# A change to a kernel

A Trainium2 kernel in raw Bass for eight cores. Each change is traced through the code before it is run; then its result is given, and at the end why.

## The inputs

From the reference program:

~~~python
kernel_name = 'mk_prb_d1_jaxref_1024_2b498a'
def setup_inputs(seed: int = 0):
    np.random.seed(seed)
    _w = jnp.asarray
    def _L0_attn_setup():
        import jax, jax.numpy as jnp
        import numpy as np
        B, S, D_IN, D_OUT = (4, 2048, 1024, 1024)
        key = jax.random.key(seed)
        ks = jax.random.split(key, 7)
        return {'X': jax.random.normal(ks[0], (B, S, D_IN), dtype=jnp.float32), 'Wq': jax.random.normal(ks[1], (D_IN, D_OUT), dtype=jnp.float32) * (1.0 / np.sqrt(D_IN)), 'bq': jax.random.normal(ks[2], (D_OUT,), dtype=jnp.float32) * 0.02, 'Wk': jax.random.normal(ks[3], (D_IN, D_OUT), dtype=jnp.float32) * (1.0 / np.sqrt(D_IN)), 'bk': jax.random.normal(ks[4], (D_OUT,), dtype=jnp.float32) * 0.02, 'Wv': jax.random.normal(ks[5], (D_IN, D_OUT), dtype=jnp.float32) * (1.0 / np.sqrt(D_IN)), 'bv': jax.random.normal(ks[6], (D_OUT,), dtype=jnp.float32) * 0.02}
    _L0_attn_in = _L0_attn_setup()
    def _L0_ffn_setup():
        import jax, jax.numpy as jnp
        import numpy as np
        EMB = 1024
        FF = 4 * EMB
        def _ternary(w):
            scale = jnp.maximum(jnp.mean(jnp.abs(w)), 1e-08)
            w_t = jnp.clip(jnp.round(w / scale), -1.0, 1.0)
            return w + jax.lax.stop_gradient(w_t - w)
        key = jax.random.key(seed)
        kx, k1, k2, kb1, kb2 = jax.random.split(key, 5)
        x = jax.random.normal(kx, (4, 2048, EMB), dtype=jnp.float32)
        lim1 = 1.0 / np.sqrt(EMB)
        lim2 = 1.0 / np.sqrt(FF)
        W1 = jax.random.uniform(k1, (FF, EMB), jnp.float32, -lim1, lim1)
        b1 = jax.random.uniform(kb1, (FF,), jnp.float32, -lim1, lim1)
        W2 = jax.random.uniform(k2, (EMB, FF), jnp.float32, -lim2, lim2)
        b2 = jax.random.uniform(kb2, (EMB,), jnp.float32, -lim2, lim2)
        return {'x': x, 'W1': W1, 'b1': b1, 'W2': W2, 'b2': b2}
    _L0_ffn_in = _L0_ffn_setup()
    _d = {
        "L0_attn_X": _L0_attn_in["X"],
        "L0_attn_Wq": _L0_attn_in["Wq"],
        "L0_attn_bq": _L0_attn_in["bq"],
        "L0_attn_Wk": _L0_attn_in["Wk"],
        "L0_attn_bk": _L0_attn_in["bk"],
        "L0_attn_Wv": _L0_attn_in["Wv"],
        "L0_attn_bv": _L0_attn_in["bv"],
        "L0_ffn_W1": _L0_ffn_in["W1"],
        "L0_ffn_b1": _L0_ffn_in["b1"],
        "L0_ffn_W2": _L0_ffn_in["W2"],
        "L0_ffn_b2": _L0_ffn_in["b2"],
    }
    _x0 = _d["L0_attn_X"]
    _d["L0_attn_X"] = jax.random.normal(jax.random.fold_in(jax.random.key(seed), 1), (16, 4096, 1024), dtype=_x0.dtype)
    del _x0
    return _d
~~~

## The kernel

This version passes the check below. Lines that stand in the diff are not repeated here, as marked.

~~~python
import numpy as np
import ml_dtypes
from contextlib import ExitStack
import concourse.bass as bass
import concourse.mybir as mybir
from concourse.bass_utils import run_bass_kernel_spmd
F32 = mybir.dt.float32
BF16 = mybir.dt.bfloat16
FP8 = mybir.dt.float8e4
AF = mybir.ActivationFunctionType
ALU = mybir.AluOpType
AX = mybir.AxisListType
D = 1024
FF = 4096
NJ = 8
NFT = 32
INV = 1.0 / 32.0
G = 8
NZ = 10
class Steps:
    def __init__(self, eng, sem):
        self.eng = eng
        self.sem = sem
        self.n = 0
    def mark(self, ins):
        ins.then_inc(self.sem, 1)
        self.n += 1
    def settle(self):
        self.eng.wait_ge(self.sem, self.n)
def build_program(nc, B, SEQ):
    NG = B * G
    NT = 4 * NG
    ROWS = B * SEQ
    assert SEQ == G * 512 and B == 2
    x_h = nc.dram_tensor("x", [ROWS, D], F32, kind="ExternalInput")
    wqt_h = nc.dram_tensor("wqt", [D, D], F32, kind="ExternalInput")
    wkt_h = nc.dram_tensor("wkt", [D, D], F32, kind="ExternalInput")
    wv_h = nc.dram_tensor("wv", [D, D], F32, kind="ExternalInput")
    w1t_h = nc.dram_tensor("w1t", [D, FF], F32, kind="ExternalInput")
    w2t_h = nc.dram_tensor("w2t", [FF, D], F32, kind="ExternalInput")
    bq_h = nc.dram_tensor("bq_l", [128, 8], F32, kind="ExternalInput")
    bk_h = nc.dram_tensor("bk_l", [128, 8], F32, kind="ExternalInput")
    b1_h = nc.dram_tensor("b1_l", [128, 32], F32, kind="ExternalInput")
    bv_h = nc.dram_tensor("bv_r", [1, D], F32, kind="ExternalInput")
    b2_h = nc.dram_tensor("b2_r", [1, D], F32, kind="ExternalInput")
    id_h = nc.dram_tensor("ident", [128, 128], BF16, kind="ExternalInput")
    tril_h = nc.dram_tensor("trilw", [128, 512], BF16, kind="ExternalInput")
    nmi_h = nc.dram_tensor("nm_init", [128, 32 * NZ], F32, kind="ExternalInput")
    zi_h = nc.dram_tensor("z_init", [128, 32 * NZ], F32, kind="ExternalInput")
    out_h = nc.dram_tensor("out", [ROWS, D], F32, kind="ExternalOutput")
    xs_h = nc.dram_tensor("xs", [G * 128, 4096], BF16, kind="Internal")
    ctx = ExitStack()
    def sb(name, shape, dt):
        return ctx.enter_context(nc.sbuf_tensor(name, shape, dt))
    def sem(name):
        return ctx.enter_context(nc.semaphore(name))
    xnt = sb("xnt", [128, G * 4096], BF16)
    w1s = sb("w1s", [128, NJ * FF], FP8)
    w2s = sb("w2s", [128, NFT * D], FP8)
    r1 = sb("r1", [128, 16384], BF16)
    r2 = sb("r2", [128, 9216], F32)
    r3 = sb("r3", [128, 2048], F32)
    b1l = sb("b1l", [128, 32], F32)
    bql = sb("bql", [128, 8], F32)
    bkl = sb("bkl", [128, 8], F32)
    bqb = sb("bqb", [128, 8], BF16)
    csb = sb("csb", [128, 8], F32)
    kap = sb("kap", [128, 1], F32)
    ident = sb("ident_sb", [128, 128], BF16)
    bst = sb("bst", [128, 4 * 12], F32)
    mv = sb("mv", [128, 4 * 2], F32)
    vpe = sb("vpe", [128, 4], F32)
    lnv = sb("lnv", [128, 4], F32)
    rstd = sb("rstd", [128, 4], F32)
    dd = sb("dd", [128, NT], F32)
    rr = sb("rr", [128, NT], F32)
    mrow = sb("mrow", [128, 32], F32)
    zrow = sb("zrow", [128, 32], F32)
    rz = sb("rz", [128, 32], F32)
    thr = sb("thr", [128, 4], F32)
    acc = sb("acc", [128, 64], F32)
    csum = sb("csum", [128, 2], F32)
    ones = sb("ones_sb", [128, 128], F32)
# ... lines 84 to 89 stand in the diff
    xld = r2[:, 0:4096]
    xnb = r2[:, 4096:6144].bitcast(BF16)
    stg = r2[:, 6144:9216]
    xo = r2[:, 0:5120]
    wv = r2[:, 5120:9216].bitcast(BF16)
    wbk = r3[:, 0:1024]
    trilw = r3[:, 1024:1280].bitcast(BF16)
    nm = r3[:, 1280:1280 + 32 * NZ]
    zc = r3[:, 1600:1600 + 32 * NZ]
    bvb = r3[:, 0:1024]
    b2b = r3[:, 1024:2048]
    ps = ctx.enter_context(nc.psum_tensor("ps", [128, 8 * 512], F32))
    def bank(b, w=512):
        return ps[:, b * 512:b * 512 + w]
# ... lines 104 to 112 stand in the diff
    d_wv = sem("d_wv")
    d_bb = sem("d_bb")
    d_xr = [sem(f"d_xr{i}") for i in range(8)]
    d_xo = [sem(f"d_xo{i}") for i in range(5)]
    d_out = [sem(f"d_out{i}") for i in range(5)]
    pe_t = sem("pe_t")
    pe_b = sem("pe_b")
    pe_a = sem("pe_a")
    pe_c = sem("pe_c")
    pe_q = sem("pe_q")
    pe_s = sem("pe_s")
    pe_r = sem("pe_r")
    pe_h = sem("pe_h")
# ... lines 126 to 131 stand in the diff
    a_q = sem("a_q")
    a_e = sem("a_e")
    a_abs = sem("a_abs")
    a_f = sem("a_f")
    a_h = sem("a_h")
    v_own = sem("v_own")
    v_bk = sem("v_bk")
    v_var = sem("v_var")
# ... lines 140 to 146 stand in the diff
    v_thr = sem("v_thr")
    v_w = sem("v_w")
    v_m = sem("v_m")
# ... lines 150 to 165 stand in the diff
            return w1t_h.ap()[j * 128:(j + 1) * 128, q * 1024:(q + 1) * 1024]
        return w2t_h.ap()[(k - 32) * 128:(k - 31) * 128, :]
    def w_dst(k):
# ... lines 169 to 200 stand in the diff
            sp.dma_start(xo[:, (k % 5) * 1024:(k % 5 + 1) * 1024], x_rows(q)).then_inc(d_xo[k % 5], 16)
        for k in range(5):
            load_xo(k)
        sp.wait_ge(v_fin, 2)
        sp.dma_start(bvb, bv_h.ap().to_broadcast([128, D])).then_inc(d_bb, 16)
        sp.dma_start(b2b, b2_h.ap().to_broadcast([128, D])).then_inc(d_bb, 16)
        for k in range(NT):
            q = 4 * order[k // 4] + k % 4
            sp.wait_ge(v_o, 2 * k + 2)
            sp.dma_start(out_h.ap()[q * 128:(q + 1) * 128, :], xo[:, (k % 5) * 1024:(k % 5 + 1) * 1024]
                         ).then_inc(d_out[k % 5], 16)
            if k % 4 == 3 and k // 4 < G:
                m = k // 4
                sp.wait_ge(pe_o, 2 * k + 2)
                sp.wait_ge(d_xs, 16 * G)
                sp.dma_start(xnt[:, m * 4096:(m + 1) * 4096], xs_h.ap()[m * 128:(m + 1) * 128, :]).then_inc(d_xr[m], 16)
            if k + 5 < NT:
                sp.wait_ge(d_out[k % 5], 16 * (k // 5 + 1))
                load_xo(k + 5)
# ... lines 220 to 243 stand in the diff
        for k in range(NT):
            gp.wait_ge(d_xo[k % 5], 16 * (k // 5 + 1))
            xt = xo[:, (k % 5) * 1024:(k % 5 + 1) * 1024]
            gp.tensor_tensor(xt, xt, b2b, ALU.add).then_inc(p_add, 1)
    def vector_prog(v):
# ... lines 249 to 258 stand in the diff
            own.settle()
            v.tensor_scalar(vpe[:], mv[:].rearrange("p (i k) -> p i k", k=2)[:, :, 1], 1e-5, None, ALU.add
                            ).then_inc(v_var, 1)
        def norm(n):
            v.wait_ge(a_rs, n + 1)
# ... lines 264 to 284 stand in the diff
                v.wait_ge(pe_t, q + 1)
                v.tensor_copy(slot[:, :, i * 128:(i + 1) * 128],
                              bank16(4 + q % 2).rearrange("p (j c) -> p j c", j=NJ)).then_inc(v_xt, 1)
        def term(n, m):
            b, g = divmod(n, G)
            c, qp = divmod(m - tb(n), 4)
            tile = 4 * g + qp
            w = 512 if c < g else (qp + 1) * 128
            src = bank(m % 4, w)
# ... lines 294 to 333 stand in the diff
            own.settle()
            own.mark(v.tensor_reduce(mrow[:], nm3, axis=AX.X, op=ALU.min))
            own.settle()
            v.tensor_tensor(nm3, nm3, mrow[:].unsqueeze(2).to_broadcast([128, 32, NZ]), ALU.subtract).then_inc(v_m, 1)
            v.wait_ge(a_f, b + 1)
            own.mark(v.tensor_tensor(zc, zc, nm, ALU.mult))
            own.settle()
            own.mark(v.tensor_reduce(zrow[:], zc3, axis=AX.X, op=ALU.add))
            own.settle()
            own.mark(v.reciprocal(rz[:], zrow[:]))
# ... lines 344 to 407 stand in the diff
        def rcol(k):
            c = 4 * order[k // 4] + k % 4
            return rr[:, c:c + 1]
        def xtile(k):
            return xo[:, (k % 5) * 1024:(k % 5 + 1) * 1024]
        def bias(k):
            v.wait_ge(p_add, k + 1)
            own.mark(v.scalar_tensor_tensor(xtile(k), bvb, rcol(k), xtile(k), ALU.mult, ALU.add))
        bias(0)
        for k in range(NT):
            v.wait_ge(pe_v, k + 1)
            own.settle()
            v.scalar_tensor_tensor(xtile(k), ps[:, 6 * 512:8 * 512], rcol(k), xtile(k), ALU.mult, ALU.add
                                   ).then_inc(v_v, 1)
            if k + 1 < NT:
                bias(k + 1)
            v.wait_ge(v_v, k + 1)
            for h in range(2):
                v.wait_ge(pe_o, 2 * k + h + 1)
                xh = xtile(k)[:, h * 512:(h + 1) * 512]
                v.tensor_tensor(xh, bank(2 * (k % 2) + h), xh, ALU.add).then_inc(v_o, 1)
    def scalar_prog(a):
        own = Steps(a, a_own)
        def rstds(n):
            a.wait_ge(v_var, n + 1)
            if n >= 1:
                a.wait_ge(v_xn, 4 * n)
            own.mark(a.activation(lnv[:], vpe[:], AF.Ln))
            own.settle()
            a.activation(rstd[:], lnv[:], AF.Exp, scale=-0.5).then_inc(a_rs, 1)
        def term(n, m):
            b, g = divmod(n, G)
            c, qp = divmod(m - tb(n), 4)
            w = 512 if c < g else (qp + 1) * 128
            col = (4 * g + qp) * NZ + (c if c < g else G)
            a.wait_ge(v_mx, m + 1)
# ... lines 444 to 495 stand in the diff
                a.wait_ge(pe_h, m + 1)
                a.activation(ht[:, f * 512:(f + 1) * 512], bank(4 + f % 2), AF.Gelu, bias=b1l[:, f:f + 1]).then_inc(a_h, 1)
    def tensor_prog(t):
        def transposes(n):
            for i in range(4):
                q = 4 * n + i
                t.wait_ge(v_xn, q + 1)
                if q >= 2:
                    t.wait_ge(v_xt, q - 1)
                for j in range(NJ):
                    k = t.transpose(bank16(4 + q % 2)[:, j * 128:(j + 1) * 128],
                                    xnb[:, i * 1024 + j * 128:i * 1024 + (j + 1) * 128], ident[:])
                k.then_inc(pe_t, 1)
        def queries(n):
            slot = (n % G) * 4096
# ... lines 511 to 516 stand in the diff
                    k = t.matmul(bank(6 + m % 2), aw[:, j * 1024 + e * 128:j * 1024 + (e + 1) * 128],
                                 xnt[:, slot + j * 512:slot + (j + 1) * 512], start=j == 0, stop=j == NJ - 1)
                k.then_inc(pe_q, 1)
        def scores(n, c):
            g = n % G
            for qp in range(4):
                m = tb(n) + 4 * c + qp
                w = 512 if c < g else (qp + 1) * 128
                if m >= 4:
                    t.wait_ge(a_e, m - 3)
                for j in range(NJ):
                    o = (n % 2) * 4096 + j * 512 + qp * 128
# ... lines 529 to 600 stand in the diff
            n = order[i]
            slot = (n % G) * 4096
            if n < G:
                t.wait_ge(d_xr[n], 16)
            for f in range(NFT):
                m = i * NFT + f
                if m >= 2:
                    t.wait_ge(a_h, m - 1)
                for j in range(NJ):
                    k = t.matmul(bank(4 + f % 2), w1s[:, j * FF + f * 128:j * FF + (f + 1) * 128],
                                 xnt[:, slot + j * 512:slot + (j + 1) * 512], start=j == 0, stop=j == NJ - 1)
                k.then_inc(pe_h, 1)
            for r in range(4):
                q = 4 * i + r
                if q == 0:
                    t.wait_ge(d_wv, 16)
                    t.wait_ge(a_e, tb(NG - 1) + 4 * G)
                else:
                    t.wait_ge(v_v, q)
                for h in range(2):
                    for j in range(NJ):
                        k = t.matmul(bank(6 + h), xnt[:, slot + j * 512 + r * 128:slot + j * 512 + (r + 1) * 128],
                                     wv[:, j * 1024 + h * 512:j * 1024 + (h + 1) * 512], start=j == 0, stop=j == NJ - 1)
                k.then_inc(pe_v, 1)
                if r == 0:
                    t.wait_ge(a_h, (i + 1) * NFT)
                for h in range(2):
                    if q >= 2:
                        t.wait_ge(v_o, 2 * (q - 2) + h + 1)
                    for f in range(NFT):
                        k = t.matmul(bank(2 * (q % 2) + h), ht[:, f * 512 + r * 128:f * 512 + (r + 1) * 128],
                                     w2s[:, f * 1024 + h * 512:f * 1024 + (h + 1) * 512], start=f == 0, stop=f == NFT - 1)
                    k.then_inc(pe_o, 1)
    blk = ctx.enter_context(nc.Block())
    blk.sync(sync_prog)
    blk.gpsimd(pool_prog)
    blk.vector(vector_prog)
    blk.scalar(scalar_prog)
    blk.tensor(tensor_prog)
    ctx.close()
    return nc
def _host_inputs(L0_attn_Wq, L0_attn_bq, L0_attn_Wk, L0_attn_bk, L0_attn_Wv, L0_attn_bv,
                 L0_ffn_W1, L0_ffn_b1, L0_ffn_W2, L0_ffn_b2):
    f32 = lambda a: np.ascontiguousarray(np.asarray(a, dtype=np.float32))
    trilw = np.ones((128, 512), dtype=ml_dtypes.bfloat16)
    trilw[:, 384:] = np.tril(np.ones((128, 128), dtype=ml_dtypes.bfloat16))
    nm_init = np.full((128, 32, NZ), 1e30, dtype=np.float32)
    z_init = np.zeros((128, 32, NZ), dtype=np.float32)
    for t in range(31):
        nm_init[:, t, NZ - 1] = 0.0
        z_init[:, t, NZ - 1] = 4096 - 128 * (t + 1)
    common = {
        "wqt": f32(np.asarray(L0_attn_Wq).T), "wkt": f32(np.asarray(L0_attn_Wk).T), "wv": f32(L0_attn_Wv),
        "w1t": f32(np.asarray(L0_ffn_W1).T), "w2t": f32(np.asarray(L0_ffn_W2).T),
        "bq_l": f32(np.asarray(L0_attn_bq).reshape(8, 128).T),
        "bk_l": f32(np.asarray(L0_attn_bk).reshape(8, 128).T),
        "b1_l": f32(np.asarray(L0_ffn_b1).reshape(32, 128).T),
        "bv_r": f32(np.asarray(L0_attn_bv).reshape(1, D)),
        "b2_r": f32(np.asarray(L0_ffn_b2).reshape(1, D)),
        "ident": np.eye(128, dtype=ml_dtypes.bfloat16),
        "trilw": trilw,
        "nm_init": nm_init.reshape(128, 32 * NZ),
        "z_init": z_init.reshape(128, 32 * NZ),
    }
    return common
def kernel(L0_attn_X, L0_attn_Wq, L0_attn_bq, L0_attn_Wk, L0_attn_bk,
           L0_attn_Wv, L0_attn_bv, L0_ffn_W1, L0_ffn_b1, L0_ffn_W2, L0_ffn_b2):
    NB, SEQ, _ = L0_attn_X.shape
    ncores = 8
    bpc = NB // ncores
    X = np.ascontiguousarray(np.asarray(L0_attn_X, dtype=np.float32)).reshape(NB * SEQ, D)
    common = _host_inputs(L0_attn_Wq, L0_attn_bq, L0_attn_Wk, L0_attn_bk, L0_attn_Wv,
                          L0_attn_bv, L0_ffn_W1, L0_ffn_b1, L0_ffn_W2, L0_ffn_b2)
    nc = bass.Bass("TRN2", target_bir_lowering=False)
    build_program(nc, bpc, SEQ)
    in_maps = []
    for c in range(ncores):
        m = dict(common)
        m["x"] = np.ascontiguousarray(X[c * bpc * SEQ:(c + 1) * bpc * SEQ, :])
        in_maps.append(m)
    res = run_bass_kernel_spmd(nc, in_maps, core_ids=list(range(ncores)))
    out = np.concatenate([np.asarray(r["out"]) for r in res.results], axis=0)
    return out.reshape(NB, SEQ, D)
~~~

## The check

Each version is built for the chip and then run in the instruction-level simulator with its race detector on. The run must end, and the outputs must be finite and agree with the reference within bounds. A version can fail by a data race, a semaphore race, a deadlock, NaN or inf, wrong values, a read of memory that it has not written, or a refusal by the build. The simulator fills memory that was never written with NaN and refuses most reads of bytes that still belong to an earlier tile.

## Change 1, to the kernel above

~~~diff
--- before.py
+++ after.py
@@ -84,6 +84,9 @@
     wq = w1s[:, 0:16384].bitcast(BF16)
     wk = w1s[:, 16384:32768].bitcast(BF16)
     bkb = w2s[:, 0:2048].bitcast(BF16)
+    wqf = xnt[:, 16384:32768].bitcast(F32)
+    wkf = [xnt[:, 8192:16384].bitcast(F32), w2s[:, 16384:32768].bitcast(F32)]
+    absb = w2s[:].bitcast(F32)
     aw = r1[:, 0:8192]
     qt = r1[:, 8192:16384]
     ht = r1
@@ -104,9 +107,12 @@
     def bank16(b):
         return ps[:, b * 512:(b + 1) * 512].bitcast(BF16)
     d_c = sem("d_c")
-    d_wq = [sem(f"d_wq{i}") for i in range(2)]
-    d_wk = [sem(f"d_wk{i}") for i in range(4)]
-    d_x = [sem(f"d_x{i}") for i in range(4)]
+    d_b = sem("d_b")
+    d_wq = [sem(f"d_wq{i}") for i in range(8)]
+    d_wk = [sem(f"d_wk{i}") for i in range(16)]
+    d_x = [sem(f"d_x{i}") for i in range(8)]
+    d_xf = [sem(f"d_xf{i}") for i in range(4)]
+    d_abs = [sem(f"d_abs{i}") for i in range(6)]
     d_stg = [sem(f"d_stg{i}") for i in range(3)]
     d_xs = sem("d_xs")
     d_ini = [sem("d_ini0"), sem("d_ini1")]
@@ -126,6 +132,8 @@
     pe_v = sem("pe_v")
     pe_o = sem("pe_o")
     a_own = sem("a_own")
+    a_wq = sem("a_wq")
+    a_dot = sem("a_dot")
     a_rs = sem("a_rs")
     a_a = sem("a_a")
     a_c = sem("a_c")
@@ -140,7 +148,8 @@
     v_xn = sem("v_xn")
     v_xt = sem("v_xt")
     v_wbk = sem("v_wbk")
-    v_dot = sem("v_dot")
+    v_wk = sem("v_wk")
+    v_kap = sem("v_kap")
     v_a = sem("v_a")
     v_mx = sem("v_mx")
     v_cs = sem("v_cs")
@@ -150,16 +159,20 @@
     v_fin = sem("v_fin")
     v_v = sem("v_v")
     v_o = sem("v_o")
+    p_wk = sem("p_wk")
+    p_dot = sem("p_dot")
     p_add = sem("p_add")
     def tb(n):
         b, g = divmod(n, G)
         return b * 4 * 36 + 2 * g * (g + 1)
-    def abs_tiles(m):
-        lo, hi = tb(1), tb(7)
-        return [k for k in range(64) if lo + k * (hi - 4 - lo) // 64 == m]
-    def tern_tiles(m):
-        lo, hi = tb(7) + 4, tb(15) + 24
-        return [k for k in range(64) if lo + k * (hi - lo) // 64 == m]
+    abs_terms = {}
+    for k in range(32):
+        abs_terms.setdefault(k * (tb(5) - 4) // 32, []).append(k)
+        abs_terms.setdefault(tb(5) + k * (tb(8) - tb(5) - 6) // 32, []).append(32 + k)
+    tern_terms = {}
+    tern_span = list(range(tb(5) + 1, tb(8) - 2)) + list(range(tb(11), tb(16) - 6))
+    for k in range(64):
+        tern_terms.setdefault(tern_span[k * len(tern_span) // 64], []).append(k)
     def w_src(k):
         if k < 32:
             j, q = divmod(k, 4)
@@ -169,32 +182,70 @@
         return w1s[:, k * 1024:(k + 1) * 1024] if k < 32 else w2s[:, (k - 32) * 1024:(k - 31) * 1024]
     def x_rows(q):
         return x_h.ap()[q * 128:(q + 1) * 128, :]
+    def x_slot(q):
+        return q % 8 if q < 24 else q % 4
+    def x_use(q):
+        return q // 8 + (x_slot(q) >= 4) if q < 24 else 2 + (q - 24) // 4 + 1
+    def x_tile(q):
+        s = x_slot(q)
+        if s == 7:
+            return absb[:, 1024:2048]
+        o = s * 1024 if s < 4 else 6144 + (s - 4) * 1024
+        return r2[:, o:o + 1024]
+    def ln_of(n):
+        g = n % G
+        if n + 3 < NG and n not in (G - 2, G - 1):
+            return [(n + 3, min(4, 4 * g + 4), min(8, 4 * g + 4))]
+        if n == G - 2:
+            return [(G + 1, 12, None)]
+        if n == G - 1:
+            return [(G + 1, None, 6), (G + 2, 20, 24)]
+        return []
+    def dots_in(n):
+        at = []
+        for m, _, kn in ln_of(n):
+            if kn is not None:
+                for i in range(4):
+                    k = kn + 4 + 2 * i
+                    if k < 4 * (n % G) + 4 and not (n == G - 1 and m == G + 2):
+                        at.append((4 * m + i, k))
+        return at
+    def dots_late(n):
+        early = [q for q, _ in dots_in(n)]
+        return [4 * m + i for m, _, kn in ln_of(n) if kn is not None for i in range(4) if 4 * m + i not in early]
+    A_REST = [(6, 0, 6), (7, 0, 7), (0, 1, 0), (1, 1, 1), (2, 1, 2), (3, 1, 3), (4, 1, 6), (5, 1, 7), (6, 1, 0), (7, 1, 1)]
     order = list(range(G, NG)) + list(range(G))
     def sync_prog(sp):
         def load_x(n):
-            for i in range(4):
-                q = 4 * n + i
-                if q >= 4:
-                    sp.wait_ge(v_dot, q - 3)
-                sp.dma_start(xld[:, i * 1024:(i + 1) * 1024], x_rows(q)).then_inc(d_x[i], 16)
-        load_x(0)
-        for dst, src in ((ident[:], id_h.ap()), (bql[:], bq_h.ap()), (bkl[:], bk_h.ap()), (b1l[:], b1_h.ap()),
-                         (trilw, tril_h.ap())):
-            sp.dma_start(dst, src).then_inc(d_c, 16)
+            for q in range(4 * n, 4 * n + 4):
+                if q >= 8:
+                    sp.wait_ge(a_dot, q - 8 + 1 if q < 28 else q - 4 + 1)
+                sp.dma_start(x_tile(q), x_rows(q)).then_inc(d_x[x_slot(q)], 16)
+        def keep(n):
+            sp.wait_ge(v_xt, 4 * n + 4)
+            sp.dma_start(xs_h.ap()[n * 128:(n + 1) * 128, :], xnt[:, n * 4096:(n + 1) * 4096]).then_inc(d_xs, 16)
+        for o in range(8):
+            sp.dma_start(wqf[:, o * 1024:(o + 1) * 1024], wqt_h.ap()[o * 128:(o + 1) * 128, :]).then_inc(d_wq[o], 16)
+        for o in range(8):
+            sp.dma_start(wkf[o // 4][:, (o % 4) * 1024 + 512:(o % 4) * 1024 + 1024],
+                         wkt_h.ap()[o * 128:(o + 1) * 128, 512:1024]).then_inc(d_wk[8 + o], 16)
         sp.dma_start(nm, nmi_h.ap()).then_inc(d_ini[0], 16)
         sp.dma_start(zc, zi_h.ap()).then_inc(d_ini[1], 16)
         load_x(1)
+        load_x(2)
+        keep(0)
+        keep(1)
+        load_x(3)
         for n in range(NG):
-            if n < G:
-                sp.wait_ge(v_xt, 4 * n + 4)
-                sp.dma_start(xs_h.ap()[n * 128:(n + 1) * 128, :], xnt[:, n * 4096:(n + 1) * 4096]).then_inc(d_xs, 16)
-            if n + 2 < NG:
-                load_x(n + 2)
+            if n + 2 < G:
+                keep(n + 2)
             if n == G - 1:
                 sp.wait_ge(v_fin, 1)
                 sp.dma_start(nm, nmi_h.ap()).then_inc(d_ini[0], 16)
                 sp.dma_start(zc, zi_h.ap()).then_inc(d_ini[1], 16)
-        sp.wait_ge(v_dot, NT)
+            if n + 4 < NG:
+                load_x(n + 4)
+        sp.wait_ge(a_dot, NT)
         sp.wait_ge(pe_t, NT)
         def load_xo(k):
             q = 4 * order[k // 4] + k % 4
@@ -220,24 +271,57 @@
         for s in range(5):
             sp.wait_ge(d_out[s], 16 * ((NT - 1 - s) // 5 + 1))
     def pool_prog(gp):
-        for i in range(2):
-            gp.dma_start(wq[:, i * 4096:(i + 1) * 4096].rearrange("p (o c) -> p o c", o=4),
-                         wqt_h.ap()[i * 512:(i + 1) * 512, :].rearrange("(o p) c -> p o c", p=128)).then_inc(d_wq[i], 16)
-        for i in range(4):
-            gp.dma_start(wk[:, i * 2048:(i + 1) * 2048].rearrange("p (o c) -> p o c", o=2),
-                         wkt_h.ap()[i * 256:(i + 1) * 256, :].rearrange("(o p) c -> p o c", p=128)).then_inc(d_wk[i], 16)
-        for k in range(128):
+        def products(n):
+            for i in range(4):
+                q = 4 * n + i
+                gp.wait_ge(v_xn, q + 1)
+                gp.tensor_tensor(x_tile(q), xnb[:, i * 1024:(i + 1) * 1024], wbk, ALU.mult).then_inc(p_dot, 1)
+        def load_abs(k):
+            if k >= 6:
+                gp.wait_ge(a_abs, k - 5)
+            s = 2 + k % 6
+            gp.dma_start(absb[:, s * 1024:(s + 1) * 1024], w_src(k)).then_inc(d_abs[k % 6], 16)
+        def load_tern(k):
             if k >= 3:
-                if k - 3 < 64:
-                    gp.wait_ge(a_abs, k - 2)
-                else:
-                    gp.wait_ge(v_w, k - 3 - 63)
-            else:
-                gp.wait_ge(d_wk[3], 16)
-            gp.dma_start(stg[:, (k % 3) * 1024:(k % 3 + 1) * 1024], w_src(k % 64)).then_inc(d_stg[k % 3], 16)
+                gp.wait_ge(v_w, k - 2)
+            gp.dma_start(stg[:, (k % 3) * 1024:(k % 3 + 1) * 1024], w_src(k)).then_inc(d_stg[k % 3], 16)
+        for dst, src in ((bql[:], bq_h.ap()), (bkl[:], bk_h.ap())):
+            gp.dma_start(dst, src).then_inc(d_b, 16)
+        for q in range(4):
+            gp.dma_start(x_tile(q), x_rows(q)).then_inc(d_xf[q], 16)
+        for dst, src in ((ident[:], id_h.ap()), (b1l[:], b1_h.ap()), (trilw, tril_h.ap())):
+            gp.dma_start(dst, src).then_inc(d_c, 16)
+        for o in range(8):
+            gp.wait_ge(d_wk[8 + o], 16)
+            gp.tensor_copy(wk[:, o * 1024 + 512:(o + 1) * 1024],
+                           wkf[o // 4][:, (o % 4) * 1024 + 512:(o % 4) * 1024 + 1024]).then_inc(p_wk, 1)
+        gp.wait_ge(p_wk, 8)
+        gp.wait_ge(v_wk, 8)
+        for k in range(6):
+            load_abs(k)
+        gp.wait_ge(v_wbk, 2)
+        products(0)
+        products(1)
+        products(2)
+        for n in range(NG):
+            if n == 5:
+                gp.wait_ge(a_dot, 24)
+                for k in range(3):
+                    load_tern(k)
+            for k in range(4 * (n % G) + 5):
+                for m, _, kn in ln_of(n):
+                    if k == kn:
+                        products(m)
+                if k < 4 * (n % G) + 4:
+                    for i in abs_terms.get(tb(n) + k, []):
+                        if i + 6 < 64:
+                            load_abs(i + 6)
+                    for i in tern_terms.get(tb(n) + k, []):
+                        if i + 3 < 64:
+                            load_tern(i + 3)
         gp.wait_ge(v_w, 64)
         gp.wait_ge(pe_t, NT)
-        gp.wait_ge(v_dot, NT)
+        gp.wait_ge(a_dot, NT)
         gp.dma_start(wv.rearrange("p (j c) -> p j c", j=NJ),
                      wv_h.ap().rearrange("(j p) c -> p j c", p=128)).then_inc(d_wv, 16)
         gp.wait_ge(d_bb, 32)
@@ -249,10 +333,13 @@
         own = Steps(v, v_own)
         def stats(n):
             for i in range(4):
-                v.wait_ge(d_x[i], 16 * (n + 1))
+                q = 4 * n + i
+                if n == 0:
+                    v.wait_ge(d_xf[i], 16)
+                else:
+                    v.wait_ge(d_x[x_slot(q)], 16 * x_use(q))
                 for h in range(2):
-                    own.mark(v.bn_stats(bst[:, i * 12 + h * 6:i * 12 + h * 6 + 6],
-                                        xld[:, i * 1024 + h * 512:i * 1024 + (h + 1) * 512]))
+                    own.mark(v.bn_stats(bst[:, i * 12 + h * 6:i * 12 + h * 6 + 6], x_tile(q)[:, h * 512:(h + 1) * 512]))
             own.settle()
             for i in range(4):
                 own.mark(v.bn_aggr(mv[:, 2 * i:2 * i + 2], bst[:, i * 12:(i + 1) * 12]))
@@ -264,21 +351,16 @@
             for i in range(4):
                 if n >= 1:
                     v.wait_ge(pe_t, 4 * (n - 1) + i + 1)
-                    v.wait_ge(v_dot, 4 * (n - 1) + i + 1)
-                v.tensor_scalar(xnb[:, i * 1024:(i + 1) * 1024], xld[:, i * 1024:(i + 1) * 1024], mv[:, 2 * i:2 * i + 1],
+                    v.wait_ge(p_dot, 4 * (n - 1) + i + 1)
+                v.tensor_scalar(xnb[:, i * 1024:(i + 1) * 1024], x_tile(4 * n + i), mv[:, 2 * i:2 * i + 1],
                                 rstd[:, i:i + 1], ALU.subtract, ALU.mult).then_inc(v_xn, 1)
-        def dots(n):
-            for i in range(4):
-                q = 4 * n + i
-                v.wait_ge(v_xn, q + 1)
-                v.scalar_tensor_tensor(xld[:, i * 1024:(i + 1) * 1024], xnb[:, i * 1024:(i + 1) * 1024], 1.0, wbk,
-                                       ALU.bypass, ALU.mult, accum_out=dd[:, q:q + 1]).then_inc(v_dot, 1)
-            v.wait_ge(v_dot, 4 * n + 4)
-            own.mark(v.tensor_scalar(dd[:, 4 * n:4 * n + 4], dd[:, 4 * n:4 * n + 4], kap[:, 0:1], None, ALU.add))
         def evac_t(n):
             g = n % G
             if n >= G:
                 v.wait_ge(d_xs, 16 * (g + 1))
+            elif n >= 2:
+                v.wait_ge(a_wq, 8)
+                v.wait_ge(p_wk, 8)
             slot = xnt[:, g * 4096:(g + 1) * 4096].rearrange("p (j c) -> p j c", j=NJ)
             for i in range(4):
                 q = 4 * n + i
@@ -294,40 +376,37 @@
             v.wait_ge(pe_s, m + 1)
             col = tile * NZ + (c if c < g else G)
             if c == g:
+                v.wait_ge(a_dot, 4 * n + qp + 1)
                 own.mark(v.scalar_tensor_tensor(src, src, dd[:, 4 * n + qp:4 * n + qp + 1], trilw[:, 512 - w:512],
                                                 ALU.add, ALU.mult))
                 own.settle()
             v.reduce_max(nm[:, col:col + 1], src, axis=AX.X, negate=True).then_inc(v_mx, 1)
         def ternary(k):
-            n = 64 + k
-            src = stg[:, (n % 3) * 1024:(n % 3 + 1) * 1024]
+            src = stg[:, (k % 3) * 1024:(k % 3 + 1) * 1024]
             w = k // 32
-            v.wait_ge(d_stg[n % 3], 16 * (n // 3 + 1))
+            v.wait_ge(d_stg[k % 3], 16 * (k // 3 + 1))
             own.mark(v.tensor_scalar(w_dst(k), src, thr[:, 2 * w + 1:2 * w + 2], None, ALU.is_lt,
                                  saturate=False))
             own.settle()
             v.scalar_tensor_tensor(w_dst(k), src, thr[:, 2 * w:2 * w + 1], w_dst(k), ALU.is_gt, ALU.subtract,
                                    saturate=False
                                    ).then_inc(v_w, 1)
-        def thresholds():
-            v.wait_ge(a_abs, 64)
-            for w in range(2):
-                v.reduce_sum(csum[:, w:w + 1], acc[:, 32 * w:32 * w + 32], axis=AX.X).then_inc(v_cs, 1)
-            v.wait_ge(pe_r, 1)
+        def thresholds(w):
+            v.wait_ge(a_abs, 32 * w + 32)
+            v.reduce_sum(csum[:, w:w + 1], acc[:, 32 * w:32 * w + 32], axis=AX.X).then_inc(v_cs, 1)
+            v.wait_ge(pe_r, w + 1)
             nw = float(FF * D)
-            for w in range(2):
-                own.mark(v.tensor_scalar(thr[:, 2 * w:2 * w + 1], bank(4)[:, w:w + 1], 0.5 / nw, 0.5e-8, ALU.mult, ALU.max))
-            own.settle()
-            for w in range(2):
-                v.tensor_scalar(thr[:, 2 * w + 1:2 * w + 2], thr[:, 2 * w:2 * w + 1], -1.0, None, ALU.mult
-                                ).then_inc(v_thr, 1)
-            v.wait_ge(v_thr, 2)
+            own.mark(v.tensor_scalar(thr[:, 2 * w:2 * w + 1], bank(4, 1), 0.5 / nw, 0.5e-8, ALU.mult, ALU.max))
+            own.settle()
+            v.tensor_scalar(thr[:, 2 * w + 1:2 * w + 2], thr[:, 2 * w:2 * w + 1], -1.0, None, ALU.mult).then_inc(v_thr, 1)
+            v.wait_ge(v_thr, w + 1)
         def final(b):
             nm3 = nm.rearrange("p (t k) -> p t k", k=NZ)
             zc3 = zc.rearrange("p (t k) -> p t k", k=NZ)
             last = tb(b * G + G - 1) + 4 * G
             v.wait_ge(v_mx, last)
             v.wait_ge(a_e, last)
+            v.wait_ge(a_dot, (b + 1) * 32)
             own.settle()
             own.mark(v.tensor_tensor(nm3[:, :, 0:G], nm3[:, :, 0:G],
                                      dd[:, b * 32:b * 32 + 32].unsqueeze(2).to_broadcast([128, 32, G]), ALU.subtract))
@@ -344,64 +423,57 @@
             own.settle()
             v.tensor_tensor(rr[:, b * 32:b * 32 + 32], zrow[:], rz[:], ALU.mult).then_inc(v_fin, 1)
         own.mark(v.memset(ones[:], 1.0))
-        stats(0)
-        v.wait_ge(d_c, 16 * 5)
+        v.wait_ge(d_b, 32)
         own.mark(v.tensor_copy(bqb[:], bql[:]))
         v.tensor_copy(bkb.rearrange("p (o m) -> p o m", o=NJ), bkl[:].unsqueeze(2).to_broadcast([128, NJ, 128])
                       ).then_inc(v_bk, 1)
+        for o in range(8):
+            v.wait_ge(d_wk[o], 16)
+            v.tensor_copy(wk[:, o * 1024:o * 1024 + 512], wkf[o // 4][:, (o % 4) * 1024:(o % 4) * 1024 + 512]
+                          ).then_inc(v_wk, 1)
+        stats(0)
+        v.wait_ge(pe_b, 2)
+        for h in range(2):
+            v.tensor_scalar(wbk[:, h * 512:(h + 1) * 512], bank(6 + h), INV, None, ALU.mult).then_inc(v_wbk, 1)
+        v.wait_ge(pe_a, 6)
+        v.tensor_scalar(aw[:, 5 * 1024:5 * 1024 + 512], bank(5), INV, None, ALU.mult).then_inc(v_a, 1)
         norm(0)
         evac_t(0)
-        v.wait_ge(pe_b, 2)
-        for h in range(2):
-            own.mark(v.tensor_scalar(wbk[:, h * 512:(h + 1) * 512], bank(6 + h), INV, None, ALU.mult))
-        own.mark(v.tensor_scalar(kap[:], bank(5, 1), INV, None, ALU.mult))
-        own.settle()
-        v.tensor_copy(mrow[:, 0:1], kap[:]).then_inc(v_wbk, 1)
-        dots(0)
         stats(1)
+        v.wait_ge(pe_c, 2)
+        v.tensor_scalar(kap[:], bank(3, 1), INV / D, None, ALU.mult).then_inc(v_kap, 1)
         norm(1)
-        for h in range(2):
-            for dt in range(1, 8, 2):
-                v.wait_ge(pe_a, 8 * h + dt + 1)
-                v.tensor_scalar(aw[:, dt * 1024 + h * 512:dt * 1024 + (h + 1) * 512], bank(dt), INV, None, ALU.mult
-                                ).then_inc(v_a, 1)
         evac_t(1)
-        dots(1)
+        stats(2)
+        norm(2)
+        v.wait_ge(d_c, 16 * 3)
         v.wait_ge(d_ini[0], 16)
         for n in range(NG):
             g = n % G
-            off = 4 * g
             if n == G:
                 v.wait_ge(d_ini[0], 32)
-            for k in range(off + 5):
-                if n != G - 1 and n + 2 < NG:
-                    if k == min(2, off):
-                        stats(n + 2)
-                    if k == min(4, off):
-                        norm(n + 2)
-                    if k == off and n != G - 2:
-                        evac_t(n + 2)
-                if n == G - 1:
-                    if k == 8:
-                        evac_t(G)
-                        dots(G)
-                        stats(G + 1)
-                    if k == 10:
-                        norm(G + 1)
-                    if k == 20:
-                        evac_t(G + 1)
-                if k == off + 4:
+            for k in range(4 * g + 5):
+                if k == 0 and n + 2 < NG and n not in (G - 2, G - 1):
+                    evac_t(n + 2)
+                if n == G - 1 and k == 4:
+                    evac_t(G)
+                if n == G - 1 and k == 16:
+                    evac_t(G + 1)
+                for m, ks, kn in ln_of(n):
+                    if k == ks:
+                        stats(m)
+                    if k == kn:
+                        norm(m)
+                if k == 4 * g + 4:
                     break
                 term(n, tb(n) + k)
-                for t in tern_tiles(tb(n) + k):
-                    ternary(t)
-            if n == G - 2:
-                thresholds()
-            elif n == G - 1:
-                dots(G + 1)
+                for i in tern_terms.get(tb(n) + k, []):
+                    ternary(i)
+            if n == 4:
+                thresholds(0)
+            if n == G - 1:
                 final(0)
-            elif n + 2 < NG:
-                dots(n + 2)
+                thresholds(1)
         final(1)
         v.wait_ge(d_bb, 32)
         v.wait_ge(v_fin, 2)
@@ -444,52 +516,70 @@
             a.activation(bank(m % 4, w), bank(m % 4, w), AF.Exp, bias=nm[:, col:col + 1], accum_out=zc[:, col:col + 1]
                          ).then_inc(a_e, 1)
         def absolute(k):
-            src = stg[:, (k % 3) * 1024:(k % 3 + 1) * 1024]
-            a.wait_ge(d_stg[k % 3], 16 * (k // 3 + 1))
+            s = 2 + k % 6
+            src = absb[:, s * 1024:(s + 1) * 1024]
+            a.wait_ge(d_abs[k % 6], 16 * (k // 6 + 1))
             a.activation(src, src, AF.Abs, accum_out=acc[:, k:k + 1]).then_inc(a_abs, 1)
-        def queries(n):
+        def dot(q):
+            a.wait_ge(p_dot, q + 1)
+            a.activation(x_tile(q), x_tile(q), AF.Identity, bias=kap[:, 0:1], accum_out=dd[:, q:q + 1]).then_inc(a_dot, 1)
+        def queries(n, late):
             for e in range(8):
                 m = 8 * n + e
                 a.wait_ge(pe_q, m + 1)
                 a.activation(qt[:, (n % 2) * 4096 + e * 512:(n % 2) * 4096 + (e + 1) * 512], bank(6 + m % 2), AF.Identity,
                              bias=csb[:, e:e + 1]).then_inc(a_q, 1)
+                if e % 2 == 1 and e // 2 < len(late):
+                    dot(late[e // 2])
+        for o in range(8):
+            a.dma_start(wkf[o // 4][:, (o % 4) * 1024:(o % 4) * 1024 + 512], wkt_h.ap()[o * 128:(o + 1) * 128, 0:512]
+                        ).then_inc(d_wk[o], 16)
+        for o in range(8):
+            a.wait_ge(d_wq[o], 16)
+            a.activation(wq[:, o * 1024:(o + 1) * 1024], wqf[:, o * 1024:(o + 1) * 1024], AF.Copy).then_inc(a_wq, 1)
         rstds(0)
+        for i in range(5):
+            a.wait_ge(pe_a, i + 1)
+            a.activation(aw[:, i * 1024:i * 1024 + 512], bank(i), AF.Copy, scale=INV).then_inc(a_a, 1)
+        for i in range(10):
+            dt, h, b = A_REST[i]
+            a.wait_ge(pe_a, 6 + i + 1)
+            a.activation(aw[:, dt * 1024 + h * 512:dt * 1024 + (h + 1) * 512], bank(b), AF.Copy, scale=INV
+                         ).then_inc(a_a, 1)
+        a.wait_ge(pe_c, 1)
+        a.activation(csb[:], bank(2, 8), AF.Copy, scale=INV).then_inc(a_c, 1)
         rstds(1)
-        for h in range(2):
-            for dt in range(0, 8, 2):
-                a.wait_ge(pe_a, 8 * h + dt + 1)
-                a.activation(aw[:, dt * 1024 + h * 512:dt * 1024 + (h + 1) * 512], bank(dt), AF.Copy, scale=INV
-                             ).then_inc(a_a, 1)
-        a.wait_ge(pe_c, 1)
-        a.activation(csb[:], bank(0, 8), AF.Copy, scale=INV).then_inc(a_c, 1)
         a.wait_ge(a_c, 1)
-        queries(0)
-        queries(1)
+        a.wait_ge(v_kap, 1)
+        queries(0, [0, 1, 2, 3])
+        rstds(2)
+        queries(1, [4, 5, 6, 7])
         a.wait_ge(d_ini[1], 16)
         for n in range(NG):
             g = n % G
-            off = 4 * g
             if n == G:
                 a.wait_ge(d_ini[1], 32)
-            for k in range(off + 5):
-                if n != G - 1 and n + 2 < NG and k == min(2, off):
-                    rstds(n + 2)
-                if n == G - 1 and k == 8:
-                    rstds(G + 1)
-                if k == off + 4:
+            for k in range(4 * g + 5):
+                for m, ks, _ in ln_of(n):
+                    if k == ks:
+                        rstds(m)
+                if k == 4 * g + 4:
                     break
                 term(n, tb(n) + k)
-                for t in abs_tiles(tb(n) + k):
-                    absolute(t)
-            if n == G - 1:
-                queries(G)
-                queries(G + 1)
-            elif n != G - 2 and n + 2 < NG:
-                queries(n + 2)
+                for i in abs_terms.get(tb(n) + k, []):
+                    absolute(i)
+                for q, kd in dots_in(n):
+                    if kd == k:
+                        dot(q)
             if g == G - 1:
                 b = n // G
                 a.wait_ge(v_m, b + 1)
                 a.activation(nm, nm, AF.Exp, scale=-1.0).then_inc(a_f, 1)
+            if n == G - 1:
+                queries(G, dots_late(n))
+                queries(G + 1, [])
+            elif n != G - 2 and n + 2 < NG:
+                queries(n + 2, ([8, 9, 10, 11] if n == 0 else []) + dots_late(n))
         for i in range(NG):
             for f in range(NFT):
                 m = i * NFT + f
@@ -511,6 +601,12 @@
             t.wait_ge(v_xt, 4 * n + 4)
             for e in range(8):
                 m = 8 * n + e
+                if e == 4 and n == 0:
+                    transposes(1)
+                if e == 4 and n in (6, G):
+                    w = 0 if n == 6 else 1
+                    t.wait_ge(v_cs, w + 1)
+                    t.matmul(bank(4, 1), ones[:], csum[:, w:w + 1], start=True, stop=True).then_inc(pe_r, 1)
                 if m >= 2:
                     t.wait_ge(a_q, m - 1)
                 for j in range(NJ):
@@ -529,72 +625,71 @@
                     k = t.matmul(bank(m % 4, w), qt[:, o:o + 128], xnt[:, c * 4096 + j * 512:c * 4096 + j * 512 + w],
                                  start=j == 0, stop=j == NJ - 1)
                 k.then_inc(pe_s, 1)
-        t.wait_ge(d_c, 16 * 5)
-        transposes(0)
         t.wait_ge(v_bk, 1)
-        t.wait_ge(v_xt, 4)
-        for i in range(2):
-            t.wait_ge(d_wq[i], 16)
-        for h in range(2):
-            for o in range(NJ):
+        for o in range(NJ):
+            t.wait_ge(a_wq, o + 1)
+            t.wait_ge(v_wk, o + 1)
+            for h in range(2):
                 k = t.matmul(bank(6 + h), bkb[:, o * 128:(o + 1) * 128], wq[:, o * 1024 + h * 512:o * 1024 + (h + 1) * 512],
                              start=o == 0, stop=o == NJ - 1)
-        k.then_inc(pe_b, 1)
-        for o in range(NJ):
-            k = t.matmul(bank(5, 1), bkb[:, o * 128:(o + 1) * 128], bqb[:, o:o + 1], start=o == 0, stop=o == NJ - 1)
-        k.then_inc(pe_b, 1)
-        for o in range(NJ):
-            if o % 2 == 0:
-                t.wait_ge(d_wk[o // 2], 16)
-            for dt in range(8):
-                if o == 0 and dt == 5:
-                    t.wait_ge(v_wbk, 1)
+                if o == NJ - 1:
+                    k.then_inc(pe_b, 1)
+            for dt in range(6):
                 k = t.matmul(bank(dt), wq[:, o * 1024 + dt * 128:o * 1024 + (dt + 1) * 128], wk[:, o * 1024:o * 1024 + 512],
                              start=o == 0, stop=o == NJ - 1)
                 if o == NJ - 1:
                     k.then_inc(pe_a, 1)
-        for dt in range(8):
-            if dt % 2 == 0:
-                t.wait_ge(a_a, dt // 2 + 1)
+        t.wait_ge(p_wk, 8)
+        for i in range(10):
+            dt, h, b = A_REST[i]
+            if i < 2:
+                t.wait_ge(v_wbk, i + 1)
+            elif i < 6:
+                t.wait_ge(a_a, i - 1)
             else:
-                t.wait_ge(v_a, dt // 2 + 1)
+                t.wait_ge(a_a, 5 + i - 6 + 1)
             for o in range(NJ):
-                k = t.matmul(bank(dt), wq[:, o * 1024 + dt * 128:o * 1024 + (dt + 1) * 128],
-                             wk[:, o * 1024 + 512:o * 1024 + 1024], start=o == 0, stop=o == NJ - 1)
+                k = t.matmul(bank(b), wq[:, o * 1024 + dt * 128:o * 1024 + (dt + 1) * 128],
+                             wk[:, o * 1024 + h * 512:o * 1024 + (h + 1) * 512], start=o == 0, stop=o == NJ - 1)
             k.then_inc(pe_a, 1)
-        t.wait_ge(a_a, 5)
+            if i == 7:
+                t.wait_ge(d_c, 16 * 3)
+                t.wait_ge(v_a, 1)
+                t.wait_ge(a_a, 5)
+                transposes(0)
+        t.wait_ge(a_a, 5 + 5 + 1)
         for e in range(8):
             for o in range(NJ):
-                k = t.matmul(bank(0)[:, e:e + 1], wk[:, o * 1024 + e * 128:o * 1024 + (e + 1) * 128], bqb[:, o:o + 1],
+                k = t.matmul(bank(2)[:, e:e + 1], wk[:, o * 1024 + e * 128:o * 1024 + (e + 1) * 128], bqb[:, o:o + 1],
                              start=o == 0, stop=o == NJ - 1)
         k.then_inc(pe_c, 1)
-        t.wait_ge(a_a, 8)
-        t.wait_ge(v_a, 8)
-        transposes(1)
+        for o in range(NJ):
+            k = t.matmul(bank(3, 1), bkb[:, o * 128:(o + 1) * 128], bqb[:, o:o + 1], start=o == 0, stop=o == NJ - 1)
+        k.then_inc(pe_c, 1)
+        t.wait_ge(a_a, 15)
         queries(0)
         queries(1)
         t.wait_ge(a_c, 1)
+        t.wait_ge(v_kap, 1)
         for n in range(NG):
             g = n % G
-            t.wait_ge(a_q, 8 * n + 8)
             for c in range(g + 1):
+                if c == 0 and n + 2 < NG and n not in (G - 2, G - 1):
+                    if n + 2 >= 7:
+                        t.wait_ge(v_thr, 1 if n < G else 2)
+                    transposes(n + 2)
                 if n == G - 1:
-                    if c == 2:
+                    if c == 1:
                         transposes(G)
-                    if c == 5:
+                    if c == 4:
                         transposes(G + 1)
-                elif n != G - 2 and n + 2 < NG and c == g:
-                    transposes(n + 2)
+                if c == 0:
+                    t.wait_ge(a_q, 8 * n + 8)
                 scores(n, c)
-            if n == G - 2:
-                t.wait_ge(v_cs, 2)
-                t.wait_ge(v_xt, 4 * G)
-                t.matmul(bank(4)[:, 0:2], ones[:], csum[:, 0:2], start=True, stop=True).then_inc(pe_r, 1)
-                t.wait_ge(v_thr, 2)
-            elif n == G - 1:
+            if n == G - 1:
                 queries(G)
                 queries(G + 1)
-            elif n + 2 < NG:
+            elif n != G - 2 and n + 2 < NG:
                 queries(n + 2)
         t.wait_ge(v_w, 64)
         for i in range(NG):
~~~

### Trace

1. Hunks in order.
 - Views: `wqf` (xnt slots 4-7), `wkf` (xnt slots 2-3 and w2s bytes 16384-32767) and `absb` (all of w2s).
 - Semaphores: `d_wq`, `d_wk`, `d_x` widened; `d_b`, `d_xf`, `d_abs`, `a_wq`, `a_dot`, `v_wk`, `v_kap`, `p_wk`, `p_dot` added; `v_dot` removed.
 - Helpers: `abs_terms`, `tern_terms`, `x_slot`, `x_use`, `x_tile`, `ln_of`, `dots_in`, `dots_late`, `A_REST`.
 - SP: weight loads by HWDGE, x loads paced by `a_dot`.
 - Pool: casts half of wk, makes products in `x_tile`, loads abs and ternary tiles.
 - Vector: stats and norm on `x_tile`; `dots` removed; `thresholds(w)` split; `term` and `final` wait on `a_dot`.
 - ACT: casts wq, evacuates A, runs `dot(q)`, which writes `dd`.
 - PE: A matmuls over banks 0-7, with transposes moved.

2. Views. `bkb` is w2s bytes 0-2047 and x slot 7 is bytes 4096-8191. The abs slots 2-7 are bytes 8192-32767, and `wkf[1]` shares their upper part. Could an abs load overwrite wk before its cast? Pool runs `gp.wait_ge(p_wk, 8)` and `gp.wait_ge(v_wk, 8)` before the first `load_abs`, so no. For xnt slots 2-7, `evac_t` waits `a_wq` 8 and `p_wk` 8. The Vector's own reads of `wkf` precede `pe_t`, since PE waited on `v_wk` 8.

3. PSUM in the A phase. The first pass fills banks 0-5, with banks 6 and 7 taking the bias row. `A_REST` i=2 (bank 0) waits `a_a` 1. i=5 (bank 3) waits 4. i=6 (bank 6) waits 6, which covers i=0. i=9 (bank 1) waits 9, which covers i=3. The transposes use banks 4 and 5 after `a_a` 5 and `v_a` 1. `csb` uses bank 2 after `a_a` 11. Queries wait `a_a` 15. Each reuse has its wait.

4. x slots. q=4..7 go to slots 4-7 with use 1. q=8 goes to slot 0 with use 1, q=20 to slot 4 with use 3, q=24 to slot 0 with use 3, and q=28 to slot 0 with use 4. These counts match the loads on each `d_x`. The reload waits are `a_dot >= q - 7` for q<28 and `q - 3` from 28 on. They assume that `a_dot = q+1` means dot q is done, so every dot must run, in order.

5. Does every dot run? ACT calls:
 - `queries(0, [0, 1, 2, 3])` runs dots 0-3.
 - `queries(1, [4, 5, 6, 7])` runs dots 4-7.
 - In the loop, `queries(n + 2, ([8, 9, 10, 11] if n == 0 else []) + dots_late(n))`.

 For n=0, `ln_of(0)` is `[(3, min(4, 4), min(8, 4))] = [(3, 4, 4)]`. In `dots_in(0)`, `k = kn + 4 + 2 * i` gives 8, 10, 12, 14 against `k < 4`, so the list is empty. `dots_late(0)` is therefore [12, 13, 14, 15], and `late` has eight entries, 8..15.

6. Inside `queries`, the dots are issued by `if e % 2 == 1 and e // 2 < len(late): dot(late[e // 2])` with e in 0..7. The qualifying e are 1, 3, 5 and 7, so the indices are 0, 1, 2 and 3. Dots 8-11 run and entries 4-7, that is q=12..15, are never issued. Does a later call pick them up? `dots_late(1)` comes from `ln_of(1) = [(4, 4, 8)]` and is 16..19. `dots_in` at n=2 and above names tiles 5 and up. Nothing returns to tile 3. `dots`, the old writer of `dd`, is removed, and the accumulator of `dot` is the only printed writer of `dd`.

7. Consequence at n=1 and n=2. After `queries(2)`, `a_dot` is 12. `queries(3)` runs dots 16..19 and takes it to 16. `load_x(5)` waits 13..16 and is released by those. It overwrites the tile-3 products in slots 4-7. Is that overwrite unordered against Pool's product? dot 16 waited `p_dot` 17, so the product of q=12 had completed; no race there. `queries(4)` runs dots 20..23 and takes the count to 20, so `load_x(6)` (17..20) is released.

8. Consequence at n=3. The Vector reaches `term` with c = g = 3, at k = 12..15. It executes `v.wait_ge(a_dot, 4 * n + qp + 1)`, that is 13..16, already satisfied by the wrong dots. Then `scalar_tensor_tensor(src, src, dd[:, 4 * n + qp:...], trilw...)` reads `dd[:, 12:13]`. No instruction has written that column. Could something block the Vector before this point? `stats(6)` at k=4 needs `load_x(6)`, released in step 7. `norm(6)` at k=8 needs `p_dot` 21..24 (Pool counts are intact) and `pe_t` 21..24 from `transposes(5)` at n=3, c=0. Neither blocks, so the read is reached. The simulator has NaN in those bytes.

9. Consequence at n=4. `load_x(7)` at sync n=3 waits `q - 3` = 25..28 for q=28..31. After tile 6 (dots 24..27) `a_dot` stands at 24, since four are missing. The next increments would come from tile 7, which needs this load. Vector `stats(7)` at n=4, k=4 waits on `d_x` forever. So the run would also hang, and `sp.wait_ge(a_dot, NT)` could only ever see 60.

10. Remaining places.
 - Ternary loads into `stg` wait `a_dot` 24, now met one tile late, at n=3; still after dot 23, so they are safe.
 - `thresholds(0)` needs `a_abs` 32. The last of those is at term 31*56//32 = 54, before tb(5) = 60; it holds.
 - `tern_terms` puts k=26 at term 140 and k=27 at 169. The w2 tiles, k>=32, come after `thresholds(1)`.
 - `kap` is scaled by `INV / D` and summed over 1024 columns, which is right.
 - Pool's products use SBUF operands only, which suits the Trainium skill's GPSIMD page, where Pool has no PSUM access.
 - `d_xs` has several DMAs on one count, with waits at partial totals in `evac_t`. The Trainium skill's DMA page says such a count can be met by other DMAs' increments. The completion rule behind that wait is not new here, and it is reached only at tile 8, after the failure.

11. Weighing. The dropped dots 12..15 are certain on every schedule. The first effect is the n=3 diagonal term reading columns 12..15 of `dd`, which nothing wrote. The hang in `load_x(7)` follows at n=4, one group later, and would be the report if the simulator let the NaN through. The forecast is a failure by a read of never-written memory, with the deadlock as the second candidate and NaN as another name for the first.

Verdict before the run: it reads memory that it has not written, or goes out of bounds (chance of passing: 3 in 100).

### Result

The version read memory that it had not written, or went out of bounds.

~~~text
RuntimeError: Attempt to read data for sbuf tensor dd (id: 24) accessed memory that's uninitialized
~~~

## Trying a fix

Steps 6 and 8 found it: the uninitialized tensor `dd` in the message is columns 12 to 15, whose dots `queries(2, ...)` drops. A repair must run late[4:] in order, before tile 4's dots; the tail of `queries` does so for any list, and the others hold at most four.

~~~diff
--- before.py
+++ after.py
@@ -532,4 +532,6 @@
                 if e % 2 == 1 and e // 2 < len(late):
                     dot(late[e // 2])
+            for q in late[4:]:
+                dot(q)
         for o in range(8):
             a.dma_start(wkf[o // 4][:, (o % 4) * 1024:(o % 4) * 1024 + 512], wkt_h.ap()[o * 128:(o + 1) * 128, 0:512]
~~~

Dots 12 to 15 now follow dots 8 to 11, so every `a_dot` count names its own column and the total reaches 64. Their products need `norm(3)`, which needs `rstds(3)`, dots 4 to 7 and `transposes(2)`, none of them behind this point of ACT, so no cycle appears. The remaining risk is a fault hidden after group 3, such as the shared `d_xs` counts or the bank 4 sum in `queries(G)`; the waits read through there hold. Chance of passing: 85 in 100.

The patched version passed the check.

The run confirms that issuing `late[4:]` clears the read; it was not run on a chip. The patch cures the fault. It gives up interleaving dots 12 to 15 with the evacuations of `queries(2, ...)`: they now follow all eight. The odd-`e` test is another place to mend. The cause says that `dd` "in the message is columns 12 to 15"; the message names only `dd`, and the columns come from the code.

## Why change 1 failed

The rule is that a semaphore counts increments and does not say which items made them. `a_dot` vouches for a column of `dd` only while every dot is issued, in order.

Before the change, `dots(n)` ran all four tiles in its own `range(4)` on Vector, the engine that later read `dd`. There was neither a fixed number of slots to fit nor a count from another engine.

By the code, a chip would read bytes that the kernel never wrote and then hang (not run): `load_x(7)` needs `a_dot` at 25, and it stops at 24.

The trace in hindsight. The forecast was right. Steps 5 and 6 decided it, and step 8 follows the satisfied wait to the right columns, 12 onward.

One detail in step 6 is false: "`dots_in` at n=2 and above names tiles 5 and up". At n = 2 `kn` is 8, so k starts at 12 and fails `k < 12`; the list is empty, and the first tile named is 6, at n = 3 with dots 24 and 25. The conclusion stands, since nothing returns to tile 3.

The hang in step 9 recounts correctly (24 against 25). The patched version issues all 64 dots, so it does not arise there. The `d_xs` doubt in step 10 is answered by the code. All eight `keep` DMAs are issued from SP before `load_x(9)`, and each of these DMAs, with 128 rows, runs on all 16 rings of that queue. Within one ring a later packet's write comes after an earlier packet's read, and `stats(9)` waits for the full counts of `load_x(9)` before Vector reaches `evac_t(G)`. So the reads of `xnt` are over by then, whichever DMAs made up the partial `d_xs` count.

To carry over. When work is moved into slots of an existing loop, compare the longest list passed with the number of slots. Check too that a count-only semaphore cannot be raised by later items in place of dropped ones.
